# A change to a kernel

A Trainium2 kernel in raw Bass. Each change is traced through the code before it is run; then its result is given, and at the end why.

## The inputs

The reference program's inputs, by name, type and shape:

~~~text
x: float32 [2, 256, 128]
ctx_1024: float32 [2, 512, 128]
g_xattn: float32 [1]
g_ffn: float32 [1]
L0_xattn_Wq1: float32 [128, 512]
L0_xattn_Wk1: float32 [128, 512]
L0_xattn_Wv1: float32 [128, 512]
L0_xattn_Wk2: float32 [128, 512]
L0_xattn_Wv2: float32 [128, 512]
L0_xattn_Wo: float32 [512, 128]
L0_xattn_bo: float32 [128]
L0_ffn_gate_w: float32 [128, 8]
L0_ffn_gate_b: float32 [8]
L0_ffn_w1: float32 [8, 128, 512]
L0_ffn_b1: float32 [8, 512]
L0_ffn_w2: float32 [8, 512, 128]
L0_ffn_b2: float32 [8, 128]
L0_ffn_ws1: float32 [128, 512]
L0_ffn_bs1: float32 [512]
L0_ffn_ws2: float32 [512, 128]
L0_ffn_bs2: float32 [128]
~~~

## The kernel

This version passes the check below. Parts that the changes do not touch are left out, as marked.

~~~python
from contextlib import ExitStack
from math import log
import concourse.bass as bass
from concourse import mybir
F32 = mybir.dt.float32
F16 = mybir.dt.float16
ALU = mybir.AluOpType
ACT = mybir.ActivationFunctionType
AX_X = mybir.AxisListType.X
P = 128
B = 2
T1 = 256
T2 = 512
D = 128
HEADS = 8
DH = 64
INNER = HEADS * DH
PAIRS = HEADS // 2
KEYS = T1 + T2
KT = KEYS // P
QT = T1 // P
NT = B * QT
NH = B * HEADS
E = 8
NE = E + 1
HID = 512
HC = HID // P
NW = 6
WK2, WK1, WQ, WV2, WV1, WO = range(NW)
RING = 7
EORDER = [E] + list(range(E))
EPS = 1e-5
S_ACTV = 64.0
S_W = 1024.0
S_SCORE = S_ACTV * S_ACTV
SHIFT_ROW = S_SCORE
P_SCALE = S_ACTV
SHIFT_P = log(P_SCALE) * DH ** 0.5
NONE = -3.0e38
PICKED = 3.0e38
KT2 = 2
UPP = KT // KT2
NPAIR = B * PAIRS
NU = NPAIR * UPP
RINGP = 7
RINGE = 3
CHUNK0 = -(UPP + 1)
DOUBLE0 = 13
FFN0 = NU
NF = B * NE
STEPS = FFN0 + NF + 4
BIAS_STEP = 13
EARLY = 3
FSPLIT0 = FFN0 - EARLY
TAIL_O0, TAIL_O1, TAIL_WO, TAIL_X, TAIL_GATE, TAIL_COMB, TAIL_B2 = TAIL_STAGES = range(7)
TAIL_STEP = [dict(zip(TAIL_STAGES, (16, 17, 19, 22, 23, 25, 26))),
             dict(zip(TAIL_STAGES, (27, 27, 28, 30, 31, 33, 34)))]
def tail_of(s):
    return [(b, t) for b in range(B) for t in TAIL_STAGES if TAIL_STEP[b][t] == s]
def chunk_of(s):
    p, c = divmod(s - CHUNK0, UPP)
    return (p, c) if 0 <= p < NPAIR else None
def chunk_last(s):
    return chunk_of(s)[1] == 0 and s > CHUNK0
def shift_of(s):
    p, r = divmod(s + 1, UPP)
    return p if r == 0 and 0 <= p < NPAIR else None
def values_of(s):
    if s >= NU + 1:
        return NH - 2 + s - (NU + 1) if s <= NU + 2 else None
    p, r = divmod(s - (UPP + 2), UPP)
    return 2 * p + r if p >= 0 and r < 2 and p < NPAIR - 1 else None
PRE = [(("tc", 0), 0), (("tx", 0), 2), (("k", 0, 0), 4), (("q", 0), 6)]
LATE = {
    -4: [(("k", 0, 1), 2)],
    -3: [(("q", 1), 7)],
    -1: [(("v", 0, 0), 6)],
    0: [(("k", 0, 2), 4), (("q", 2), 7)],
    1: [(("v", 0, 1), 6), (("v", 0, 2), 7)],
    2: [(("v", 0, 3), 4), (("v", 0, 4), 5)],
    3: [(("v", 0, 5), 6), (("k", 0, 3), 4)],
    4: [(("q", 3), 7), (("tc", 1), 4)],
    5: [(("k", 1, 0), 4)],
    6: [(("k", 1, 1), 4)],
    7: [(("v", 1, 0), 7), (("v", 1, 1), 4)],
    8: [(("k", 1, 2), 4)],
    9: [(("v", 1, 2), 7), (("v", 1, 3), 4)],
    10: [(("k", 1, 3), 4)],
    11: [(("v", 1, 4), 7), (("v", 1, 5), 4)],
}
PLACED = PRE + [it for s in sorted(LATE) for it in LATE[s]]
ITEMS = [it for it, _ in PLACED]
BANK = [bank for _, bank in PLACED]
NI = len(ITEMS)
WARM_START, WARM_LAYERNORM = 14, 9
def late_items(s):
    n = len(PRE) + sum(len(LATE[r]) for r in LATE if r < s)
    return list(range(n, n + len(LATE.get(s, []))))
def banks_of(n):
    return {BANK[n], BANK[n] + 1} if ITEMS[n][0] == "k" else {BANK[n]}
def before(n, banks):
    return max([m + 1 for m in range(n) if banks_of(m) & set(banks)], default=0)
def items_ready(*items):
    return max(ITEMS.index(it) for it in items) + 1
SPLIT_BEFORE = {1: [WK2, WK1], 2: [WQ]}
SPLIT_ORDER = [WK2, WK1, WQ, WV2, WV1, WO]
BY_POOL = [WV2, WV1, WO]
SPLIT_AT = {w: sum(1 for v in SPLIT_ORDER[:SPLIT_ORDER.index(w) + 1] if v not in BY_POOL) for w in SPLIT_ORDER}
def score_buf(u):
    return 0 if u < DOUBLE0 else (u - DOUBLE0 + 1) % 2
def score_before(u):
    return max([v + 1 for v in range(u) if score_buf(v) == score_buf(u)], default=0)
LO_LAST = NU - 1
HB = 3
SHARED_LO = range(NF - 1, NF)
def shared(k):
    return sum(1 for m in SHARED_LO if m < k)
def hi_count(k):
    return k + shared(k)
def hid_parts(k):
    return [(0, HC // 2), (HC // 2, HC)] if k in SHARED_LO else [(0, HC)]
def plan_misc():
    uses = []
# ... lines 124 to 129 left out
MISC = plan_misc()
def block_kernel(nc, x, ctx_in, g_xattn, g_ffn, Wq1, Wk1, Wv1, Wk2, Wv2, Wo, bo,
                 gate_w, gate_b, w1, b1, w2, b2, ws1, bs1, ws2, bs2, out):
    stack = ExitStack()
    with stack:
        def sb(name, shape, dt):
            return stack.enter_context(nc.sbuf_tensor(name, shape, dt))
        def sem(name):
            return stack.enter_context(nc.semaphore(name))
        x_sb = sb("x_sb", [P, NT, D], F32)
        prob = sb("prob", [P, RINGE, 2 * KT2 * T1], F32)
        xT = sb("xT", [P, 2, B * T1], F16)
        cT = sb("cT", [P, 2, B * T2], F16)
# ... lines 143 to 158 left out
        ones_row = sb("ones_row", [P, P], F16)
        shift = sb("shift", [P, 2, T1], F16)
# ... lines 161 to 203 left out
        banks = stack.enter_context(nc.psum_tensor("banks", [P, 8, 512], F32))
        def span(first, n):
            return banks[:, first:first + 2, :].rearrange("p a n -> p (a n)")[:, 0:n]
        def units(u):
            first = 2 + 2 * score_buf(u)
            return banks[:, first:first + 2, :]
        o_ps = banks[:, 6, 0:QT * (DH + 1)].rearrange("p (q d) -> p q d", q=QT)
        misc = banks[:, 7, :]
        def tail_bank(b, s):
            return banks[:, 6, :] if (b, s) == (1, TAIL_O1) else misc
# ... lines 214 to 219 left out
        consts = sem("consts")
# ... lines 221 to 228 left out
        item_ps = sem("item_ps")
        item_hi, item_lo = sem("item_hi"), sem("item_lo")
# ... lines 231 to 234 left out
        shift_done = sem("shift_done")
# ... lines 236 to 261 left out
        def ring_a(w):
            n = SPLIT_ORDER.index(w)
            return ring[:, n // 2, n % 2, :]
        def ring_f(j):
            return ring[:, (3 + j) % RING]
        def wait_split(engine, w):
            if w in BY_POOL:
                engine.wait_ge(wp_lo, BY_POOL.index(w) + 1)
            else:
                engine.wait_ge(w_lo, SPLIT_AT[w])
        def ctx_cols(b, t):
            return slice(b * T2 + t * P, b * T2 + (t + 1) * P)
        def item_out(n):
            kind = ITEMS[n][0]
            return span(BANK[n], KEYS) if kind == "k" else banks[:, BANK[n], :]
# ... lines 277 to 279 left out
            def load_a(w):
                dst = ring_a(w)
                if w == WO:
                    sp.dma_start(dst.rearrange("p (c n) -> p c n", n=D),
                                 Wo.rearrange("(c p) n -> p c n", p=P)).then_inc(ld_w[w], 16)
                else:
                    sp.dma_start(dst, w_d[w]).then_inc(ld_w[w], 16)
# ... lines 287 to 324 left out
        def _(pool):
            n = 0
            def link(ins):
                nonlocal n
                n += 1
                ins.then_inc(pool_chain, 1)
                pool.wait_ge(pool_chain, n)
            nc.gpsimd.memset(c_mhalf[:, :], -0.5).then_inc(consts, 1)
            link(nc.gpsimd.memset(ident[:, :], 0.0))
            nc.gpsimd.affine_select(out=ident[:, :], in_=ident[:, :], compare_op=ALU.not_equal, fill=1.0,
                                    base=0, pattern=[[-1, P]], channel_multiplier=1).then_inc(consts, 1)
            pool.wait_ge(consts, 2)
            link(nc.gpsimd.memset(pick_q[:, :, :], 0.0))
            for half in range(2):
                link(nc.gpsimd.affine_select(out=pick_q[:, :, :], in_=pick_q[:, :, :], compare_op=ALU.not_equal,
                                             fill=1.0 / SHIFT_ROW, base=-DH * half, pattern=[[-1, QT], [0, P]],
                                             channel_multiplier=1))
            nc.gpsimd.memset(nmax[:, :, :], 0.0).then_inc(consts, 1)
            nc.gpsimd.memset(ones_row[:, :], SHIFT_ROW).then_inc(consts, 1)
            pool.wait_ge(var_ready, 1)
            nc.gpsimd.tensor_tensor(rstd[:, 0:NT], vare[:, 0:NT], c_mhalf[:, 0:NT], ALU.pow).then_inc(rstd_ready, 1)
            pool.wait_ge(rstd_ready, 1)
            nc.gpsimd.memset(v_hi[:, :, :, DH:DH + 1], S_ACTV).then_inc(consts, 1)
            link(nc.gpsimd.memset(c_sw[:, :], S_W))
            link(nc.gpsimd.memset(c_e[:, :], 2.718281828459045))
            nc.gpsimd.memset(logit[:, :, :], NONE).then_inc(consts, 1)
            nc.gpsimd.memset(pick8[:, :, :], NONE).then_inc(consts, 1)
            nc.gpsimd.memset(comb[:, :, :], 1.0).then_inc(consts, 1)
            def early_hi(j):
                pool.wait_ge(ld_f[j], 32)
                nc.gpsimd.tensor_tensor(wf[:, 0, EORDER[j], :, :].rearrange("p a n -> p (a n)"),
                                        ring_f(j).rearrange("p a n -> p (a n)"),
                                        c_sw[:, :].broadcast_to([P, 2 * 512]), ALU.mult).then_inc(e_hi, 1)
            def early_scaled(j):
                src = ring_f(j).rearrange("p a n -> p (a n)")
                pool.wait_ge(e_hi, j + 1)
                nc.gpsimd.tensor_tensor(src, src, c_sw[:, :].broadcast_to([P, 2 * 512]), ALU.mult).then_inc(e_scaled, 1)
            def early_lo(j):
                pool.wait_ge(e_scaled, j + 1)
                nc.gpsimd.tensor_tensor(wf[:, 1, EORDER[j], :, :].rearrange("p a n -> p (a n)"),
                                        ring_f(j).rearrange("p a n -> p (a n)"),
                                        wf[:, 0, EORDER[j], :, :].rearrange("p a n -> p (a n)"),
                                        ALU.subtract).then_inc(e_lo, 1)
            def lo_by_pool(w):
                n = BY_POOL.index(w)
                pool.wait_ge(wp_hi, n + 1)
                pool.wait_ge(wp_scaled, n + 1)
                nc.gpsimd.tensor_tensor(wa[:, 1, w, :], ring_a(w), wa[:, 0, w, :], ALU.subtract).then_inc(wp_lo, 1)
            def add_bias():
                pool.wait_ge(tanh_done, 1)
                pool.wait_ge(ld_bo, 16)
                link(nc.gpsimd.tensor_scalar(bo_sb[:, :], bo_sb[:, :], gates[:, 2:3], None, ALU.mult))
                pool.wait_ge(xn_ready, NT)
                for t in range(NT):
                    nc.gpsimd.tensor_tensor(x_sb[:, t, :], x_sb[:, t, :], bo_sb[:, :], ALU.add).then_inc(xb_done, 1)
# ... lines 380 to 385 left out
            def prob_lo(u):
                pool.wait_ge(ph_act, u + 1)
                nc.gpsimd.tensor_tensor(p_lo[:, u % RINGP, :, :].rearrange("p a n -> p (a n)"), prob[:, u % RINGE, :],
                                        p_hi[:, u % RINGP, :, :].rearrange("p a n -> p (a n)"),
                                        ALU.subtract).then_inc(pl_done, 1)
# ... lines 391 to 437 left out
        def _(act):
            def split_a(w):
                act.wait_ge(ld_w[w], 16)
                nc.scalar.activation(wa[:, 0, w, :], ring_a(w), ACT.Copy, scale=S_W).then_inc(w_hi, 1)
            def tanh_gates():
# ... lines 443 to 447 left out
                nc.scalar.activation(scales[:, 1:2], gates[:, 3:4], ACT.Copy, scale=1.0 / S_W).then_inc(scales_done, 1)
            def scaled_for_pool(w):
                act.wait_ge(ld_w[w], 16)
                nc.scalar.activation(wa[:, 0, w, :], ring_a(w), ACT.Copy, scale=S_W).then_inc(wp_hi, 1)
                act.wait_ge(wp_hi, BY_POOL.index(w) + 1)
                nc.scalar.activation(ring_a(w), ring_a(w), ACT.Copy, scale=S_W).then_inc(wp_scaled, 1)
            def item_of(n):
                item = ITEMS[n]
                for w in SPLIT_BEFORE.get(n, []):
                    split_a(w)
                act.wait_ge(item_ps, n + 1)
                src = item_out(n)
                kind = item[0]
                if kind == "tx":
                    dst, s = xT[:, 0, :], S_ACTV
                elif kind == "tc":
                    dst, s = cT[:, 0, item[1] * T2:(item[1] + 1) * T2], S_ACTV
                elif kind == "k":
                    _, b, p = item
                    dst, s = k_nat[:, 0, b, p, :], 1.0 / S_W
                elif kind == "q":
                    dst, s = q_nat[:, 0, :, item[1], :], 1.0 / S_W
                    src = src.rearrange("p (b n) -> p b n", b=B)
                else:
                    _, b, t = item
                    dst, s = v_hi[:, b * KT + t, :, 0:DH], 1.0 / S_W
                    src = src.rearrange("p (h d) -> p h d", d=DH)
                nc.scalar.activation(dst, src, ACT.Copy, scale=s).then_inc(item_hi, 1)
            for n in range(len(PRE)):
                if n == 2:
                    tanh_gates()
                item_of(n)
            scaled_for_pool(WV2)
            def exp_unit(u):
                act.wait_ge(score_ps, u + 1)
                if u >= RINGE:
                    act.wait_ge(pl_done, u - RINGE + 1)
                nc.scalar.activation(prob[:, u % RINGE, :], units(u).rearrange("p a n -> p (a n)"), ACT.Exp,
                                     scale=DH ** -0.5 / S_SCORE).then_inc(exp_done, 1)
            def make_hi(u):
                act.wait_ge(exp_done, u + 1)
                if u >= RINGP:
                    act.wait_ge(pv_ps, 2 * QT * ((u - RINGP) // UPP + 1))
                nc.scalar.activation(p_hi[:, u % RINGP, :, :].rearrange("p a n -> p (a n)"), prob[:, u % RINGE, :],
                                     ACT.Copy).then_inc(ph_act, 1)
            def normal_rows(b):
                act.wait_ge(rstd_ready, 2 + b)
                for t in range(QT * b, QT * b + QT):
                    nc.scalar.activation(xn[:, t, :], acc[:, t, :], ACT.Identity, bias=away[:, 1, t:t + 1],
                                         scale=rstd[:, NT + t:NT + t + 1]).then_inc(xn_ready, 1)
            def combine(b):
                act.wait_ge(gate_sum, b + 1)
                tiles = slice(QT * b, QT * b + QT)
                for t in range(QT * b, QT * b + QT):
                    nc.scalar.activation(comb[:, t, 0:E], first[:, t, :], ACT.Identity,
                                         scale=gtop[:, t, 0:1]).then_inc(comb_part, 1)
                act.wait_ge(comb_part, QT * (b + 1))
                nc.scalar.activation(comb_s[:, tiles, :], comb[:, tiles, :], ACT.Identity,
                                     scale=scales[:, 1:2]).then_inc(comb_ready, 1)
            for i in range(CHUNK0, STEPS):
                items = late_items(i)
                if i == -2:
                    scaled_for_pool(WV1)
                if i == -1:
                    scaled_for_pool(WO)
                for b in range(B):
                    if i == TAIL_STEP[b][TAIL_X]:
                        normal_rows(b)
                    if i == TAIL_STEP[b][TAIL_COMB]:
                        combine(b)
                for b, s in tail_of(i - 1):
                    if s in (TAIL_O0, TAIL_O1):
                        act.wait_ge(misc_ps, MISC[(s, b)] + 1)
                        t = QT * b + s
                        nc.scalar.activation(oT[:, 0, t, :], tail_bank(b, s), ACT.Copy,
                                             scale=S_ACTV).then_inc(misc_hi, 1)
                    if s == TAIL_X:
                        act.wait_ge(misc_ps, MISC[(s, b)] + 1)
                        nc.scalar.activation(x2h[:, 0, b * T1:(b + 1) * T1], misc[:, 0:T1], ACT.Copy,
                                             scale=S_ACTV).then_inc(misc_hi, 1)
                if 0 <= i < NU:
                    exp_unit(i)
                for n in items[0:1]:
                    item_of(n)
                if 0 <= i < NU:
                    make_hi(i)
                for n in items[1:]:
                    item_of(n)
                k = i - FFN0
                if 0 <= k < NF:
                    e = EORDER[k % NE]
                    if k < 2:
                        act.wait_ge(pl_done, NU - 2 + k)
                    else:
                        act.wait_ge(hl_done, k - 1)
                        if shared(k - 1) > 0:
                            act.wait_ge(hd_done, shared(k - 1))
                    for c in range(HC):
                        act.wait_ge(h_ps, HC // 2 * k + c // 2 + 1)
                        nc.scalar.activation(hid[:, k % 2, c * T1:(c + 1) * T1],
                                             span(2 * (k % 2), HC * T1)[:, c * T1:(c + 1) * T1], ACT.Gelu,
                                             bias=b1T[:, e * HC + c:e * HC + c + 1],
                                             scale=1.0 / (S_ACTV * S_W)).then_inc(gelu_done, 1)
                j = i - FSPLIT0
                if EARLY <= j < NE:
# ... lines 553 to 555 left out
        def _(dve):
            n_chain = 0
            n_mhi = 0
            def mark(ins):
                nonlocal n_chain
                n_chain += 1
                ins.then_inc(dve_chain, 1)
            def settle():
                dve.wait_ge(dve_chain, n_chain)
            def link(ins):
                mark(ins)
                settle()
            def row_statistics(src, first, tiles):
                for t in range(tiles):
                    mark(nc.vector.bn_stats(stats[:, first + t, :], src[:, t, :]))
                settle()
                for t in range(tiles):
                    last = nc.vector.bn_aggr(mv[:, first + t, :], stats[:, first + t, :])
                    if first > 0 and t == tiles - 1:
                        last.then_inc(var_ready, 1)
                    else:
                        mark(last)
                settle()
                if first > 0:
                    return
                nc.vector.tensor_scalar(vare[:, first:first + tiles], mv[:, first:first + tiles, 1], EPS, None,
                                        ALU.add).then_inc(var_ready, 1)
            def normalise_rows(src, first, tiles, phase):
                dve.wait_ge(rstd_ready, phase)
                for t in range(tiles):
                    nc.vector.tensor_scalar(xn[:, (first + t) % NT, :], src[:, t, :], mv[:, first + t, 0:1],
                                            rstd[:, first + t:first + t + 1], ALU.subtract,
                                            ALU.mult).then_inc(xn_ready, 1)
            def split_a(w):
                dve.wait_ge(w_hi, SPLIT_AT[w])
                nc.vector.scalar_tensor_tensor(out=wa[:, 1, w, :], in0=ring_a(w), scalar=S_W, in1=wa[:, 0, w, :],
                                               op0=ALU.mult, op1=ALU.subtract).then_inc(w_lo, 1)
            def item_of(n):
                item = ITEMS[n]
                if item[0] == "tx":
                    normalise_rows(x_sb, 0, NT, 1)
                for w in SPLIT_BEFORE.get(n, []):
                    split_a(w)
                dve.wait_ge(item_hi, n + 1)
                src = item_out(n)
                kind = item[0]
                if kind == "tx":
                    dst, hi, s = xT[:, 1, :], xT[:, 0, :], S_ACTV
                elif kind == "tc":
                    cols = slice(item[1] * T2, (item[1] + 1) * T2)
                    dst, hi, s = cT[:, 1, cols], cT[:, 0, cols], S_ACTV
                elif kind == "k":
                    _, b, p = item
                    dst, hi, s = k_nat[:, 1, b, p, :], k_nat[:, 0, b, p, :], 1.0 / S_W
                elif kind == "q":
                    dst, hi, s = q_nat[:, 1, :, item[1], :], q_nat[:, 0, :, item[1], :], 1.0 / S_W
                    src = src.rearrange("p (b n) -> p b n", b=B)
                else:
                    t = item[1] * KT + item[2]
                    dst, hi, s = v_lo[:, t, :, :], v_hi[:, t, :, 0:DH], 1.0 / S_W
                    src = src.rearrange("p (h d) -> p h d", d=DH)
                nc.vector.scalar_tensor_tensor(out=dst, in0=src, scalar=s, in1=hi, op0=ALU.mult,
                                               op1=ALU.subtract).then_inc(item_lo, 1)
# ... lines 619 to 621 left out
            for n in range(len(PRE)):
                item_of(n)
            def part_max(p, c):
                dve.wait_ge(max_ps, UPP * p + c + 1)
                if c < QT:
                    src, dst = banks[:, 0:2, :], part[:, p % 2, 0, :, c]
                else:
                    src, dst = banks[:, 0:2, :].rearrange("p h (q n) -> p h q n", q=QT), part[:, p % 2, 1, :, :]
                nc.vector.tensor_reduce(dst, src, AX_X, ALU.max).then_inc(part_done, 1)
            def whole_max(p):
                if p == 0:
                    dve.wait_ge(consts, 4)
                dve.wait_ge(part_done, UPP * (p + 1))
                nc.vector.tensor_reduce(nmax[:, p % 2, :].rearrange("p (h n) -> p h n", h=2)[:, :, 0:QT],
                                        part[:, p % 2, :, :, :].rearrange("p a h q -> p h q a"), AX_X, ALU.max,
                                        negate=True).then_inc(nmax_done, 1)
            def shift_out(p):
                dve.wait_ge(shift_ps, p + 1)
                if p >= 2:
                    dve.wait_ge(score_ps, UPP * (p - 1))
                nc.vector.scalar_tensor_tensor(
                    out=shift[:, p % 2, :].rearrange("p (q n) -> p q n", q=QT),
                    in0=banks[:, 0, 0:P].unsqueeze(1).broadcast_to([P, QT, P]), scalar=SHIFT_P * SHIFT_ROW,
                    in1=pick_q[:, :, :], op0=ALU.add, op1=ALU.mult).then_inc(shift_done, 1)
            def reciprocals(j):
                dve.wait_ge(pv_ps, QT * (j + 1))
                mark(nc.vector.reciprocal(rsum[:, j, :], o_ps[:, :, DH]))
            def normalise(j):
                b, h = divmod(j, HEADS)
                settle()
                nc.vector.tensor_tensor(o_sb[:, QT * b:QT * b + QT, h * DH:(h + 1) * DH], o_ps[:, :, 0:DH],
                                        rsum[:, j, :].unsqueeze(2).broadcast_to([P, QT, DH]),
                                        ALU.mult).then_inc(o_done, 1)
            def lo_of_misc(dst, hi, n, src=misc):
                nc.vector.scalar_tensor_tensor(out=dst, in0=src[:, 0:n], scalar=S_ACTV, in1=hi, op0=ALU.mult,
                                               op1=ALU.subtract).then_inc(misc_done, 1)
            def tail_first(b, s):
                tiles = slice(QT * b, QT * b + QT)
                if s == TAIL_COMB:
                    dve.wait_ge(gate_done, b + 1)
                    link(nc.vector.tensor_reduce(gsum[:, tiles], first[:, tiles, :], AX_X, ALU.add))
                    nc.vector.reciprocal(gtop[:, tiles, 0], gsum[:, tiles]).then_inc(gate_sum, 1)
            def tail(b, s):
                nonlocal n_mhi
                tiles = slice(QT * b, QT * b + QT)
                cols = slice(b * T1, (b + 1) * T1)
                dve.wait_ge(misc_ps, MISC[(s, b)] + 1)
                if s in (TAIL_O0, TAIL_O1, TAIL_X):
                    n_mhi += 1
                    dve.wait_ge(misc_hi, n_mhi)
                if s in (TAIL_O0, TAIL_O1):
                    t = QT * b + s
                    lo_of_misc(oT[:, 1, t, :], oT[:, 0, t, :], INNER, tail_bank(b, s))
                elif s == TAIL_WO:
                    dve.wait_ge(xb_done, NT)
                    dve.wait_ge(scales_done, 2)
                    nc.vector.scalar_tensor_tensor(
                        out=acc[:, tiles, :].rearrange("p t d -> p (t d)"), in0=misc[:, 0:QT * D],
                        scalar=scales[:, 0:1], in1=x_sb[:, tiles, :].rearrange("p t d -> p (t d)"),
                        op0=ALU.mult, op1=ALU.add).then_inc(misc_done, 1)
                    dve.wait_ge(misc_done, MISC[(s, b)] + 1)
                    row_statistics(acc[:, tiles, :], NT + QT * b, QT)
                elif s == TAIL_X:
                    link(nc.vector.tensor_copy(x2T[:, cols], misc[:, 0:T1]))
                    lo_of_misc(x2h[:, 1, cols], x2h[:, 0, cols], T1)
                elif s == TAIL_GATE:
                    nc.vector.tensor_tensor(logit[:, tiles, 0:E], misc[:, 0:QT * E].rearrange("p (t e) -> p t e", e=E),
                                            gb[:, :].unsqueeze(1).broadcast_to([P, QT, E]),
                                            ALU.add).then_inc(misc_done, 1)
                    dve.wait_ge(misc_done, MISC[(s, b)] + 1)
                    for t in range(QT * b, QT * b + QT):
                        mark(nc.vector.max(top8[:, t, :], logit[:, t, 0:E]))
                    settle()
                    link(nc.vector.tensor_reduce(pick8[:, tiles, 0:2], top8[:, tiles, 0:2].unsqueeze(3), AX_X, ALU.max))
                    for t in range(QT * b, QT * b + QT):
                        last = nc.vector.match_replace(marked[:, t, :], pick8[:, t, :], logit[:, t, :], PICKED)
                        if t < QT * b + QT - 1:
                            mark(last)
                    last.then_inc(pick_done, 1)
                elif s == TAIL_COMB:
                    nc.vector.tensor_copy(combT[:, cols], misc[0:NE, 0:T1]).then_inc(misc_done, 1)
                elif s == TAIL_B2:
                    nc.vector.scalar_tensor_tensor(
                        out=acc[:, tiles, :].rearrange("p t d -> p (t d)"), in0=misc[:, 0:QT * D],
                        scalar=gates[:, 3:4], in1=acc[:, tiles, :].rearrange("p t d -> p (t d)"),
                        op0=ALU.mult, op1=ALU.add).then_inc(misc_done, 1)
                    dve.wait_ge(misc_done, MISC[(s, b)] + 1)
            def last_lo(u):
                dve.wait_ge(ph_act, u + 1)
                nc.vector.tensor_tensor(p_lo[:, u % RINGP, :, :].rearrange("p a n -> p (a n)"), prob[:, u % RINGE, :],
                                        p_hi[:, u % RINGP, :, :].rearrange("p a n -> p (a n)"),
                                        ALU.subtract).then_inc(pd_done, 1)
            for i in range(CHUNK0, STEPS):
                if i - 1 == LO_LAST:
                    last_lo(LO_LAST)
                k = i - FFN0 - 1
                if 0 <= k < NF:
                    if k >= HB:
                        dve.wait_ge(y_ps, k - HB + 1)
                    for c0, c1 in hid_parts(k):
                        dve.wait_ge(gelu_done, HC * k + c1)
                        cols = slice(c0 * T1, c1 * T1)
                        nc.vector.tensor_copy(hid_hi[:, k % HB, cols], hid[:, k % 2, cols]).then_inc(hh_done, 1)
                    if k in SHARED_LO:
                        dve.wait_ge(hh_done, hi_count(k + 1))
                        nc.vector.tensor_tensor(hid_lo[:, k % HB, cols], hid[:, k % 2, cols],
                                                hid_hi[:, k % HB, cols], ALU.subtract).then_inc(hd_done, 1)
                if shift_of(i) is not None:
                    shift_out(shift_of(i))
                if chunk_of(i) is not None and not chunk_last(i):
                    p, c = chunk_of(i)
                    part_max(p, c)
                    if c == UPP - 1:
                        whole_max(p)
                for b, s in tail_of(i - 1):
                    tail(b, s)
                for b, s in tail_of(i):
                    tail_first(b, s)
                if values_of(i) is not None:
                    reciprocals(values_of(i))
                    normalise(values_of(i))
                for n in late_items(i):
                    item_of(n)
                if chunk_of(i) is not None and chunk_last(i):
                    part_max(*chunk_of(i))
                k = i - FFN0 - 3
                if 0 <= k < NF:
                    b, e = k // NE, EORDER[k % NE]
                    dve.wait_ge(y_ps, k + 1)
                    if k % NE == 0:
                        dve.wait_ge(comb_ready, b + 1)
                    for t in range(QT):
                        if k >= 1:
                            dve.wait_ge(y_done, QT * (k - 1) + t + 1)
                        nc.vector.scalar_tensor_tensor(
                            out=acc[:, QT * b + t, :], in0=banks[:, 4 + k % 2, t * D:(t + 1) * D],
                            scalar=comb_s[:, QT * b + t, e:e + 1], in1=acc[:, QT * b + t, :],
                            op0=ALU.mult, op1=ALU.add).then_inc(y_done, 1)
                j = i - FSPLIT0 - 1
                if EARLY <= j < NE:
                    dve.wait_ge(f_hi, j - EARLY + 1)
                    e = EORDER[j]
                    nc.vector.scalar_tensor_tensor(
# ... lines 765 to 768 left out
                if i == BIAS_STEP:
                    dve.wait_ge(misc_ps, MISC[("b1", 0)] + 1)
                    nc.vector.tensor_copy(b1T[:, :], misc[:, 0:NE * HC]).then_inc(misc_done, 1)
        @block.tensor
        def _(pe):
            def three(dst, w, a, start=True, stop=True):
                nc.tensor.matmul(dst, w[0], a[0], start=start, stop=False)
                nc.tensor.matmul(dst, w[0], a[1], start=False, stop=False)
                return nc.tensor.matmul(dst, w[1], a[0], start=False, stop=stop)
            def w_pair(w, cols):
                return wa[:, 0, w, cols], wa[:, 1, w, cols]
            def x_pair(cols):
                return xT[:, 0, cols], xT[:, 1, cols]
            def c_pair(cols):
                return cT[:, 0, cols], cT[:, 1, cols]
            def keep_warm(n, bank):
                for _ in range(n):
                    nc.tensor.matmul(banks[:, bank, 0:256], zeros[:, 0:P], zeros[:, :],
                                     start=True, stop=True)
            pe.wait_ge(zeros_ready, 1)
            keep_warm(WARM_START, 6)
            pe.wait_ge(consts, 2)
            def read_out(n):
                if n > 0:
                    pe.wait_ge(item_lo, n)
            def item_of(n):
                item = ITEMS[n]
                kind = item[0]
                dst = item_out(n)
                read_out(before(n, banks_of(n)))
                if kind == "tx":
                    keep_warm(WARM_LAYERNORM, 6)
                    for t in range(NT):
                        pe.wait_ge(xn_ready, t + 1)
                        last = nc.tensor.transpose(dst[:, t * P:(t + 1) * P], xn[:, t, :], ident[:, :])
                elif kind == "tc":
                    b = item[1]
                    pe.wait_ge(ld_ctx[b], 16)
                    for t in range(T2 // P):
                        last = nc.tensor.transpose(dst[:, t * P:(t + 1) * P], ctx_sb[b][:, t, :],
                                                   ident[:, :])
                elif kind == "k":
                    _, b, p = item
                    pair = slice(p * P, (p + 1) * P)
                    wait_split(pe, WK2)
                    pe.wait_ge(item_lo, ITEMS.index(("tc", b)) + 1)
                    three(dst[:, 0:T2], w_pair(WK2, pair), c_pair(slice(b * T2, (b + 1) * T2)))
                    wait_split(pe, WK1)
                    pe.wait_ge(item_lo, ITEMS.index(("tx", 0)) + 1)
                    last = three(dst[:, T2:KEYS], w_pair(WK1, pair), x_pair(slice(b * T1, (b + 1) * T1)))
                elif kind == "q":
                    p = item[1]
                    wait_split(pe, WQ)
                    last = three(dst, w_pair(WQ, slice(p * P, (p + 1) * P)), x_pair(slice(0, B * T1)))
                else:
                    _, b, t = item
                    if t < T2 // P:
                        wait_split(pe, WV2)
                        pe.wait_ge(item_lo, ITEMS.index(("tc", b)) + 1)
                        last = three(dst, c_pair(ctx_cols(b, t)), w_pair(WV2, slice(0, INNER)))
                    else:
                        wait_split(pe, WV1)
                        at = b * T1 + (t - T2 // P) * P
                        last = three(dst, x_pair(slice(at, at + P)), w_pair(WV1, slice(0, INNER)))
                last.then_inc(item_ps, 1)
            for n in range(len(PRE)):
                item_of(n)
            def q_of(p, half, hl, cols):
                b, pp = divmod(p, PAIRS)
                return q_nat[DH * half:DH * half + DH, hl, b, pp, cols]
            def k_of(p, half, hl, cols):
                b, pp = divmod(p, PAIRS)
                return k_nat[DH * half:DH * half + DH, hl, b, pp, cols]
            def max_chunk(p, c):
                b, pp = divmod(p, PAIRS)
                if c == 0:
                    pe.wait_ge(item_hi, items_ready(("k", b, pp), ("q", pp)))
                    if p == 0:
                        read_out(before(NI, [0, 1]))
                    else:
                        pe.wait_ge(shift_done, p)
                else:
                    pe.wait_ge(part_done, UPP * p + c)
                if c < QT:
                    for half in range(2):
                        last = nc.tensor.matmul(banks[:, half, :], q_of(p, half, 0, slice(c * P, c * P + P)),
                                                k_of(p, half, 0, slice(0, T2)), start=True, stop=True)
                else:
                    for q in range(QT):
                        for half in range(2):
                            last = nc.tensor.matmul(banks[:, half, q * T1:(q + 1) * T1],
                                                    q_of(p, half, 0, slice(q * P, q * P + P)),
                                                    k_of(p, half, 0, slice(T2, KEYS)), start=True, stop=True)
                last.then_inc(max_ps, 1)
            def shift_row(p):
                pe.wait_ge(nmax_done, p + 1)
                nc.tensor.transpose(banks[:, 0, 0:P], nmax[:, p % 2, :], ident[:, :]).then_inc(shift_ps, 1)
            def scores(u):
                p, third = divmod(u, UPP)
                b, pp = divmod(p, PAIRS)
                if score_before(u) > 0:
                    pe.wait_ge(exp_done, score_before(u))
                else:
                    read_out(before(NI, [2 + 2 * score_buf(u), 3 + 2 * score_buf(u)]))
                if third == 0:
                    pe.wait_ge(item_lo, items_ready(("k", b, pp), ("q", pp)))
                dst = units(u)
                every = slice(0, T1)
                for n in range(KT2):
                    t = KT2 * third + n
                    keys = slice(t * P, (t + 1) * P)
                    cols = slice(n * T1, (n + 1) * T1)
                    for half in range(2):
                        nc.tensor.matmul(dst[:, half, cols], k_of(p, half, 0, keys), q_of(p, half, 0, every),
                                         start=True, stop=False)
                    for half in range(2):
                        nc.tensor.matmul(dst[:, half, cols], k_of(p, half, 1, keys), q_of(p, half, 0, every),
                                         start=False, stop=False)
                    for half in range(2):
                        nc.tensor.matmul(dst[:, half, cols], k_of(p, half, 0, keys), q_of(p, half, 1, every),
                                         start=False, stop=False)
                    if u == 0 and n == 0:
                        pe.wait_ge(consts, 5)
                    if third == 0 and n == 0:
                        pe.wait_ge(shift_done, p + 1)
                    for half in range(2):
                        rows = slice(DH * half, DH * half + DH)
                        last = nc.tensor.matmul(dst[:, half, cols], ones_row[rows, :], shift[rows, p % 2, :],
                                                start=False, stop=True)
                last.then_inc(score_ps, 1)
            def bank7_free(use):
                if MISC[use] == 0:
                    read_out(before(NI, [7]))
                else:
                    pe.wait_ge(misc_done, MISC[use])
            def values(j):
                p, half = divmod(j, 2)
                b, h = divmod(j, HEADS)
                if j == 0:
                    read_out(before(NI, [6]))
                else:
                    pe.wait_ge(o_done, j)
                if h == 0:
                    pe.wait_ge(item_lo, items_ready(*[("v", b, t) for t in range(KT)]))
                for q in range(QT):
                    for t in range(KT):
                        u = UPP * p + t // KT2
                        if half == 0 and q == 0 and t % KT2 == 0:
                            if u == LO_LAST:
                                pe.wait_ge(pd_done, 1)
                            else:
                                pe.wait_ge(pl_done, u + 1)
                        cols = slice(t % KT2 * T1 + q * P, t % KT2 * T1 + q * P + P)
                        vh, vl = v_hi[:, b * KT + t, h, :], v_lo[:, b * KT + t, h, :]
                        ph, pl = p_hi[:, u % RINGP, half, cols], p_lo[:, u % RINGP, half, cols]
                        nc.tensor.matmul(o_ps[:, q, :], ph, vh, start=(t == 0), stop=False, skip_group_check=True)
                        nc.tensor.matmul(o_ps[:, q, 0:DH], ph, vl, start=False, stop=False, skip_group_check=True)
                        last = nc.tensor.matmul(o_ps[:, q, :], pl, vh, start=False, stop=(t == KT - 1),
                                                skip_group_check=True)
                    last.then_inc(pv_ps, 1)
            def tail(b, s):
                if (b, s) != (1, TAIL_O1):
                    bank7_free((s, b))
                if s in (TAIL_O0, TAIL_O1):
                    pe.wait_ge(o_done, HEADS * (b + 1))
                    for c in range(INNER // P):
                        last = nc.tensor.transpose(tail_bank(b, s)[:, c * P:(c + 1) * P],
                                                   o_sb[:, QT * b + s, c * P:(c + 1) * P], ident[:, :])
                elif s == TAIL_WO:
                    wait_split(pe, WO)
                    for q in range(QT):
                        t = QT * b + q
                        for c in range(INNER // P):
                            cols = slice(c * P, (c + 1) * P)
                            last = three(misc[:, q * D:(q + 1) * D], (oT[:, 0, t, cols], oT[:, 1, t, cols]),
                                         w_pair(WO, cols), start=(c == 0), stop=(c == INNER // P - 1))
                elif s == TAIL_X:
                    pe.wait_ge(xn_ready, NT + QT * (b + 1))
                    for q in range(QT):
                        last = nc.tensor.transpose(misc[:, q * P:(q + 1) * P], xn[:, QT * b + q, :], ident[:, :])
                elif s == TAIL_GATE:
                    pe.wait_ge(ld_rows, 96)
                    for q in range(QT):
                        at = b * T1 + q * P
                        last = nc.tensor.matmul(misc[:, q * E:(q + 1) * E], x2T[:, at:at + P], gw[:, :],
                                                start=True, stop=True)
                elif s == TAIL_COMB:
                    pe.wait_ge(comb_ready, b + 1)
                    for q in range(QT):
                        last = nc.tensor.transpose(misc[0:NE, q * P:(q + 1) * P], comb[:, QT * b + q, :],
                                                   ident[:, :])
                else:
                    for q in range(QT):
                        at = b * T1 + q * P
                        last = nc.tensor.matmul(misc[:, q * D:(q + 1) * D], combT[:, at:at + P], b2_rows[:, :],
                                                start=True, stop=True)
                last.then_inc(misc_ps, 1)
            for i in range(CHUNK0, STEPS):
                if 0 <= i < NU:
                    scores(i)
                if shift_of(i) is not None:
                    shift_row(shift_of(i))
                if chunk_of(i) is not None and not chunk_last(i):
                    max_chunk(*chunk_of(i))
                k = i - FFN0
                if 0 <= k < NF:
                    b, e = k // NE, EORDER[k % NE]
                    if k == 0:
                        pe.wait_ge(shift_done, NPAIR)
                    if k == 1:
                        pe.wait_ge(exp_done, NU)
                    if k >= 2:
                        pe.wait_ge(gelu_done, HC * (k - 1))
                    if k < EARLY:
                        pe.wait_ge(e_lo, k + 1)
                    elif k < NE:
                        pe.wait_ge(f_lo, k - EARLY + 1)
                    if k % NE == 0:
                        pe.wait_ge(misc_done, MISC[(TAIL_X, b)] + 1)
                    tok = slice(b * T1, (b + 1) * T1)
                    for c in range(HC):
                        cols = slice(c * P, (c + 1) * P)
                        last = three(span(2 * (k % 2), HC * T1)[:, c * T1:(c + 1) * T1],
                                     (wf[:, 0, e, 0, cols], wf[:, 1, e, 0, cols]),
                                     (x2h[:, 0, tok], x2h[:, 1, tok]))
                        if c % 2 == 1:
                            last.then_inc(h_ps, 1)
                if values_of(i) is not None:
                    values(values_of(i))
                for n in late_items(i):
                    item_of(n)
                if chunk_of(i) is not None and chunk_last(i):
                    max_chunk(*chunk_of(i))
                k = i - FFN0 - 2
                if 0 <= k < NF:
                    e = EORDER[k % NE]
                    pe.wait_ge(hl_done, k + 1)
                    if k >= 2:
                        pe.wait_ge(y_done, QT * (k - 1))
                    for q in range(QT):
                        for c in range(HC):
                            if q == 0 and c == HC // 2 and k in SHARED_LO:
                                pe.wait_ge(hd_done, shared(k) + 1)
                            at = c * T1 + q * P
                            cols = slice(c * P, (c + 1) * P)
                            last = three(banks[:, 4 + k % 2, q * D:(q + 1) * D],
                                         (hid_hi[:, k % HB, at:at + P], hid_lo[:, k % HB, at:at + P]),
                                         (wf[:, 0, e, 1, cols], wf[:, 1, e, 1, cols]),
                                         start=(c == 0), stop=(c == HC - 1))
                    last.then_inc(y_ps, 1)
                if i == BIAS_STEP:
                    pe.wait_ge(ld_rows, 96)
                    bank7_free(("b1", 0))
                    nc.tensor.transpose(misc[:, 0:NE * HC], b1_rows[:, :],
                                        ident[0:NE * HC, 0:NE * HC]).then_inc(misc_ps, 1)
                for b, s in tail_of(i):
                    tail(b, s)
_INS = ['x', 'ctx_1024', 'g_xattn', 'g_ffn', 'L0_xattn_Wq1', 'L0_xattn_Wk1', 'L0_xattn_Wv1', 'L0_xattn_Wk2',
        'L0_xattn_Wv2', 'L0_xattn_Wo', 'L0_xattn_bo', 'L0_ffn_gate_w', 'L0_ffn_gate_b', 'L0_ffn_w1', 'L0_ffn_b1',
        'L0_ffn_w2', 'L0_ffn_b2', 'L0_ffn_ws1', 'L0_ffn_bs1', 'L0_ffn_ws2', 'L0_ffn_bs2']
_OUTS = [((B, T1, D), 'float32')]
def kernel(**inputs):
# ... lines 1031 to 1033 left out
    from concourse.bass_utils import run_bass_kernel_spmd as _run
    nc = _bacc.Bacc("TRN2", target_bir_lowering=False, num_devices=1)
    arrays, args = {}, []
    for name in _INS:
        a = _np.ascontiguousarray(inputs[name])
        arrays[f"in_{name}_dram"] = a
        args.append(nc.dram_tensor(f"in_{name}_dram", a.shape, _mybir.dt.from_np(a.dtype), kind="ExternalInput").ap())
    for i, (shape, dtype) in enumerate(_OUTS):
        dt = _mybir.dt.from_np(_np.dtype(dtype))
        args.append(nc.dram_tensor(f"out_{i}_dram", shape, dt, kind="ExternalOutput").ap())
# ... lines 1044 to 1048 left out
~~~

## The check

Each version is built for the chip and then run in the instruction-level simulator with its race detector on. The run must end, and the outputs must be finite and agree with the reference within bounds. A version can fail by a data race, a semaphore race, a deadlock, NaN or inf, wrong values, a read of memory that it has not written, or a refusal by the build. The simulator fills memory that was never written with NaN and refuses most reads of bytes that still belong to an earlier tile.

## Change 1, to the kernel above

~~~diff
--- before.py
+++ after.py
@@ -44,8 +44,8 @@
 NU = NPAIR * UPP
 RINGP = 7
 RINGE = 3
-CHUNK0 = -(UPP + 1)
-DOUBLE0 = 13
+CHUNK0 = -UPP
+DOUBLE0 = 15
 FFN0 = NU
 NF = B * NE
 STEPS = FFN0 + NF + 4
@@ -60,8 +60,6 @@
 def chunk_of(s):
     p, c = divmod(s - CHUNK0, UPP)
     return (p, c) if 0 <= p < NPAIR else None
-def chunk_last(s):
-    return chunk_of(s)[1] == 0 and s > CHUNK0
 def shift_of(s):
     p, r = divmod(s + 1, UPP)
     return p if r == 0 and 0 <= p < NPAIR else None
@@ -72,30 +70,35 @@
     return 2 * p + r if p >= 0 and r < 2 and p < NPAIR - 1 else None
 PRE = [(("tc", 0), 0), (("tx", 0), 2), (("k", 0, 0), 4), (("q", 0), 6)]
 LATE = {
-    -4: [(("k", 0, 1), 2)],
-    -3: [(("q", 1), 7)],
+    -3: [(("k", 0, 1), 4)],
+    -2: [(("q", 1), 7)],
     -1: [(("v", 0, 0), 6)],
-    0: [(("k", 0, 2), 4), (("q", 2), 7)],
-    1: [(("v", 0, 1), 6), (("v", 0, 2), 7)],
-    2: [(("v", 0, 3), 4), (("v", 0, 4), 5)],
-    3: [(("v", 0, 5), 6), (("k", 0, 3), 4)],
-    4: [(("q", 3), 7), (("tc", 1), 4)],
-    5: [(("k", 1, 0), 4)],
-    6: [(("k", 1, 1), 4)],
+    0: [(("v", 0, 1), 6), (("v", 0, 2), 7)],
+    1: [(("k", 0, 2), 4)],
+    2: [(("q", 2), 7), (("v", 0, 3), 6)],
+    3: [(("v", 0, 4), 6), (("v", 0, 5), 7)],
+    4: [(("k", 0, 3), 4)],
+    5: [(("q", 3), 7), (("tc", 1), 4)],
+    6: [(("k", 1, 0), 4)],
     7: [(("v", 1, 0), 7), (("v", 1, 1), 4)],
-    8: [(("k", 1, 2), 4)],
+    8: [(("k", 1, 1), 4)],
     9: [(("v", 1, 2), 7), (("v", 1, 3), 4)],
-    10: [(("k", 1, 3), 4)],
+    10: [(("k", 1, 2), 4)],
     11: [(("v", 1, 4), 7), (("v", 1, 5), 4)],
+    12: [(("k", 1, 3), 4)],
 }
 PLACED = PRE + [it for s in sorted(LATE) for it in LATE[s]]
 ITEMS = [it for it, _ in PLACED]
 BANK = [bank for _, bank in PLACED]
 NI = len(ITEMS)
-WARM_START, WARM_LAYERNORM = 14, 9
+WARM_START, WARM_LAYERNORM, WARM_STEP = 14, 9, (2, 4, 5)
 def late_items(s):
     n = len(PRE) + sum(len(LATE[r]) for r in LATE if r < s)
     return list(range(n, n + len(LATE.get(s, []))))
+def items_at(s):
+    if s >= 0:
+        return late_items(s)
+    return [n for r in range(CHUNK0, 0) for n in late_items(r)] if s == -1 else []
 def banks_of(n):
     return {BANK[n], BANK[n] + 1} if ITEMS[n][0] == "k" else {BANK[n]}
 def before(n, banks):
@@ -505,11 +508,6 @@
                 nc.scalar.activation(comb_s[:, tiles, :], comb[:, tiles, :], ACT.Identity,
                                      scale=scales[:, 1:2]).then_inc(comb_ready, 1)
             for i in range(CHUNK0, STEPS):
-                items = late_items(i)
-                if i == -2:
-                    scaled_for_pool(WV1)
-                if i == -1:
-                    scaled_for_pool(WO)
                 for b in range(B):
                     if i == TAIL_STEP[b][TAIL_X]:
                         normal_rows(b)
@@ -527,11 +525,11 @@
                                              scale=S_ACTV).then_inc(misc_hi, 1)
                 if 0 <= i < NU:
                     exp_unit(i)
-                for n in items[0:1]:
-                    item_of(n)
-                if 0 <= i < NU:
                     make_hi(i)
-                for n in items[1:]:
+                if i == -1:
+                    scaled_for_pool(WV1)
+                    scaled_for_pool(WO)
+                for n in late_items(i):
                     item_of(n)
                 k = i - FFN0
                 if 0 <= k < NF:
@@ -726,13 +724,13 @@
                         dve.wait_ge(hh_done, hi_count(k + 1))
                         nc.vector.tensor_tensor(hid_lo[:, k % HB, cols], hid[:, k % 2, cols],
                                                 hid_hi[:, k % HB, cols], ALU.subtract).then_inc(hd_done, 1)
-                if shift_of(i) is not None:
-                    shift_out(shift_of(i))
-                if chunk_of(i) is not None and not chunk_last(i):
+                if chunk_of(i) is not None:
                     p, c = chunk_of(i)
                     part_max(p, c)
                     if c == UPP - 1:
                         whole_max(p)
+                if shift_of(i) is not None:
+                    shift_out(shift_of(i))
                 for b, s in tail_of(i - 1):
                     tail(b, s)
                 for b, s in tail_of(i):
@@ -740,10 +738,8 @@
                 if values_of(i) is not None:
                     reciprocals(values_of(i))
                     normalise(values_of(i))
-                for n in late_items(i):
+                for n in items_at(i):
                     item_of(n)
-                if chunk_of(i) is not None and chunk_last(i):
-                    part_max(*chunk_of(i))
                 k = i - FFN0 - 3
                 if 0 <= k < NF:
                     b, e = k // NE, EORDER[k % NE]
@@ -874,27 +870,25 @@
                     pe.wait_ge(item_lo, items_ready(("k", b, pp), ("q", pp)))
                 dst = units(u)
                 every = slice(0, T1)
-                for n in range(KT2):
-                    t = KT2 * third + n
-                    keys = slice(t * P, (t + 1) * P)
-                    cols = slice(n * T1, (n + 1) * T1)
-                    for half in range(2):
-                        nc.tensor.matmul(dst[:, half, cols], k_of(p, half, 0, keys), q_of(p, half, 0, every),
-                                         start=True, stop=False)
-                    for half in range(2):
-                        nc.tensor.matmul(dst[:, half, cols], k_of(p, half, 1, keys), q_of(p, half, 0, every),
-                                         start=False, stop=False)
-                    for half in range(2):
-                        nc.tensor.matmul(dst[:, half, cols], k_of(p, half, 0, keys), q_of(p, half, 1, every),
-                                         start=False, stop=False)
-                    if u == 0 and n == 0:
-                        pe.wait_ge(consts, 5)
-                    if third == 0 and n == 0:
-                        pe.wait_ge(shift_done, p + 1)
-                    for half in range(2):
-                        rows = slice(DH * half, DH * half + DH)
-                        last = nc.tensor.matmul(dst[:, half, cols], ones_row[rows, :], shift[rows, p % 2, :],
-                                                start=False, stop=True)
+                tiles = [(n, half, slice(n * T1, (n + 1) * T1), slice((KT2 * third + n) * P, (KT2 * third + n + 1) * P))
+                         for n in range(KT2) for half in range(2)]
+                for n, half, cols, keys in tiles:
+                    nc.tensor.matmul(dst[:, half, cols], k_of(p, half, 0, keys), q_of(p, half, 0, every),
+                                     start=(n == 0), stop=False)
+                for n, half, cols, keys in tiles:
+                    nc.tensor.matmul(dst[:, half, cols], k_of(p, half, 1, keys), q_of(p, half, 0, every),
+                                     start=False, stop=False)
+                for n, half, cols, keys in tiles:
+                    nc.tensor.matmul(dst[:, half, cols], k_of(p, half, 0, keys), q_of(p, half, 1, every),
+                                     start=False, stop=False)
+                if u == 0:
+                    pe.wait_ge(consts, 5)
+                if third == 0:
+                    pe.wait_ge(shift_done, p + 1)
+                for n, half, cols, keys in tiles:
+                    rows = slice(DH * half, DH * half + DH)
+                    last = nc.tensor.matmul(dst[:, half, cols], ones_row[rows, :], shift[rows, p % 2, :],
+                                            start=False, stop=(n == KT2 - 1))
                 last.then_inc(score_ps, 1)
             def bank7_free(use):
                 if MISC[use] == 0:
@@ -964,11 +958,11 @@
                                                 start=True, stop=True)
                 last.then_inc(misc_ps, 1)
             for i in range(CHUNK0, STEPS):
+                if i % UPP == UPP - 1 and chunk_of(i) is not None:
+                    max_chunk(*chunk_of(i))
                 if 0 <= i < NU:
                     scores(i)
-                if shift_of(i) is not None:
-                    shift_row(shift_of(i))
-                if chunk_of(i) is not None and not chunk_last(i):
+                if i % UPP != UPP - 1 and chunk_of(i) is not None:
                     max_chunk(*chunk_of(i))
                 k = i - FFN0
                 if 0 <= k < NF:
@@ -995,10 +989,15 @@
                             last.then_inc(h_ps, 1)
                 if values_of(i) is not None:
                     values(values_of(i))
-                for n in late_items(i):
-                    item_of(n)
-                if chunk_of(i) is not None and chunk_last(i):
-                    max_chunk(*chunk_of(i))
+                if i < 0:
+                    for n in late_items(i):
+                        item_of(n)
+                    keep_warm(WARM_STEP[i - CHUNK0], 2)
+                if shift_of(i) is not None:
+                    shift_row(shift_of(i))
+                if i >= 0:
+                    for n in late_items(i):
+                        item_of(n)
                 k = i - FFN0 - 2
                 if 0 <= k < NF:
                     e = EORDER[k % NE]
~~~

### Trace

1. The diff, hunk by hunk.
 - Constants: `CHUNK0` goes from -(UPP+1) to -UPP and `DOUBLE0` from 13 to 15. With KEYS = 768, KT = 6 and KT2 = 2, UPP = 3, NPAIR = 8, NU = 24 and CHUNK0 = -3.
 - `chunk_last` is removed.
 - `LATE` is reordered with new banks. `WARM_STEP` and `items_at` are new.
 - ACT: `scaled_for_pool(WV1)` and `(WO)` both sit at i = -1; `make_hi` follows `exp_unit` directly; all items come after it.
 - DVE: `part_max`/`whole_max` now precede `shift_out`; items use `items_at`.
 - PE scores: order regrouped over both n, `start=(n == 0)`, `stop=(n == KT2 - 1)`, waits moved. Banks 2 to 5.
 - PE loop: the c = 2 chunk precedes scores, `shift_row` follows values, `keep_warm` goes on bank 2.

2. Item numbering. PRE is tc0=0, tx=1, k00=2, q0=3. Late: k01=4, q1=5, v00=6, v01=7, v02=8, k02=9, q2=10, v03=11, v04=12, v05=13, k03=14, q3=15, tc1=16, k10=17, v10=18, v11=19, k11=20, v12=21, v13=22, k12=23, v14=24, v15=25, k13=26. NI = 27 = 2 tc + 1 tx + 8 k + 4 q + 12 v, so none is lost. PE, ACT and DVE all run this order; the DVE list at -1 is `range(-3, 0)`, giving [4, 5, 6], and nothing at -3 or -2.

3. Does delaying DVE items 4 to 6 deadlock the prologue? PE, i = -3: `max_chunk(0,0)` needs item_hi 4 and item_lo 1; item 4 on banks 4,5 needs item_lo 3; the warm matmuls wait for nothing. i = -2: `max_chunk(0,1)` needs part_done 1; item 5 on bank 7 has no predecessor. i = -1: `max_chunk(0,2)` needs part_done 2; item 6 on bank 6 needs item_lo 4 and wp_lo 1; `shift_row(0)` needs nmax_done 1. DVE has item_lo = 4 from PRE, then runs three `part_max`, `whole_max(0)` and `shift_out(0)` (shift_ps 1), then items 4 to 6. No PE wait before `shift_row(0)` asks for item_lo above 4, so the chain moves.

4. ACT at i = -1 runs both `scaled_for_pool` before item 6. Item 6 on PE needs wp_lo 1, the WV2 part, scaled before the loop. WV1 (wp_lo 2) is first used by v04 at step 3. ACT waits only on `ld_w` and its own increments here. The Pool's main loop is left out; its wp waits still count in order WV2, WV1, WO.

5. `keep_warm(WARM_STEP[i - CHUNK0], 2)`: indices 0, 1, 2 for i = -3, -2, -1. Bank 2 was last read for tx, item 1. Is that read over? PE item k00 executed `pe.wait_ge(item_lo, ITEMS.index(("tx", 0)) + 1)`, that is 2, and DVE's increment follows ACT's item_hi. No other item names bank 2 or 3, k01 having moved to 4. `scores(0)` follows on the same queue; the Trainium skill states that matmul PSUM writes land in issue order.

6. Banks of late items. Step 0: v01 on bank 6 waits 7, v02 on 7 waits 6. Step 1: k02 on 4,5 waits 5. Step 2: q2 on 7 waits 9, v03 on 6 waits 8. Step 3: v04 waits 12, v05 waits 11. Step 5: q3 waits 14, tc1 on 4 waits 15. Step 6: k10 waits 17, tc1 itself. Step 8: k11 waits 20 (v11). Step 12: k13 waits 26. Each value is produced by DVE in an earlier step, except none: tc1 and q3 share a step but not a bank. `read_out` computes these from `before`, so the new banks are covered.

7. `DOUBLE0 = 15`: units 0 to 14 use banks 2,3, unit 15 banks 4,5, unit 16 banks 2,3. `scores(15)` has `score_before` 0, so it waits `read_out(27)`; k13 is read by DVE at step 12. `scores(16)` waits exp_done 15, `scores(17)` exp_done 16. Unit 23 is on 4,5; FFN k = 1 waits exp_done 24 before y at k = 0 writes bank 4. This stays ordered.

8. Operand readiness. `max_chunk(p,0)` is at step 3p-3: p=1 needs item_hi 6 at step 0; p=2 needs 11 at step 3 (q2 from step 2); p=3 needs 16 at step 6 (q3 from step 5); p=7 needs 27 at step 18. `scores` with u = 3p comes three steps later and needs the same item_lo counts. All producers precede. Values(0) at step 5 needs item_lo 13 for bank 6 and 14 for the batch; step 3 gives both. Values(8) at step 17 needs 26, reached at step 11. The first misc use at step 13 needs 25 for bank 7, also step 11.

9. Banks 0,1 in the new loop order. Step 2 on PE: `max_chunk(1,2)` waits part_done 5; `scores(2)` waits exp_done 2; `shift_row(1)` waits nmax_done 2; then items. DVE step 2: `part_max(1,2)`, `whole_max(1)`, `shift_out(1)` waiting shift_ps 2, then items. Step 3 on PE: `scores(3)` waits shift_done 2, `max_chunk(2,0)` the same. So `shift_out` has read bank 0 before PE overwrites it, and max chunks alternate through part_done. Last: step 20 gives (7,2) and shift 7; step 23 has no chunk, which the guard catches.

10. Could values before `shift_row` make a cycle? At step 5 PE runs `values(0)`, then `shift_row(2)`, while DVE holds at `shift_out(2)`. `values(0)` needs pl_done 3 and item_lo 14, both independent of DVE step 5. At step 8 `values(2)` needs o_done 2, from DVE step 6. At step 17 o_done 8 comes from step 15, where `values_of(15)` is 7. No cycle.

11. Ring buffers. `shift_out(2)` waits score_ps 3, so shift slot 0 is free. `part_max(p,0)` now follows `shift_out(p-1)`, whose shift_ps wait already implies the earlier `whole_max` finished. ACT `make_hi(7)` waits pv_ps 4, given by values(1) at PE step 6; that step waits nothing from ACT step 7. `make_hi(10)` waits 8, from step 9. These hold.

12. Score accumulation. Per half there is one bank. Order: (n0,h0) start, (n0,h1) start, (n1,h0) and (n1,h1) without start. The Trainium skill says that a first_mm matmul clears the written-bits of the whole 2 KiB bank on the written quadrants, and a matmul without it overwrites where the bit is clear. M = 128, so all four quadrants clear. Columns 256:512 are overwritten by n = 1, then both accumulate three more products. Does any later start clear n = 0? None: `start=(n == 0)` occurs only in the first pass. For u = 16 a stale bank is cleared the same way. The halves use different row groups and different banks, so row tiles do not meet in one bank.

13. The group check is not shown: `values` passes `skip_group_check=True` and scores do not. Here each bank opens once and its final matmul has `stop=(n == KT2 - 1)`; no second start arrives while it is open. A check tracked by columns rather than by bank could object; the Trainium skill does not say, so a small doubt remains.

14. Removed names. `chunk_last` has no remaining printed use; the Pool loop and `plan_misc` are partly left out. The moved waits for consts 5 and shift_done p+1 still precede the first `ones_row`/`shift` matmul of the pair.

15. Weighing: no wait cycle, unread bank or uncovered read was found. The riskiest new access is the n = 1 score matmul without its own start, covered by `start=(n == 0)` on the same bank just before it. The forecast is that the run finishes with correct values; the residual risk is a group check.

Verdict before the run: it passes the check (chance of passing: 84 in 100).

### Result

The version passed the check. It also gave the right result on a Trainium2 chip.

## Why change 1 passed

A near version failed with a data race:

~~~text
PsumBankConflict: PSUM bank conflict (core 0): Activation READ(banks) and the earlier PE WRITE(banks) both use PSUM bank 5, partitions 0-31, and nothing orders them: the earlier instruction is PE instruction #56 and engine Activation is only synchronized with PE instructions through #48.
Prior Instruction I-1256 :  PE Matmult out=[dt.float32@banks_set+2560:[[4096, 128], [1, 256]]] in=[dt.float16@zeros_set:[[256, 128], [1, 256]], dt.float16@zeros_set:[[256, 128], [1, 128]]] start_tensor_calc=True stop_tensor_calc=True tile_size=(128, 128) tile_position=(0, 0) 
[cut]
~~~

From that version to this one:

~~~diff
--- before.py
+++ after.py
@@ -92,5 +92,5 @@
 BANK = [bank for _, bank in PLACED]
 NI = len(ITEMS)
-WARM_START, WARM_LAYERNORM, WARM_STEP = 14, 9, 8
+WARM_START, WARM_LAYERNORM, WARM_STEP = 14, 9, (2, 4, 5)
 def late_items(s):
     n = len(PRE) + sum(len(LATE[r]) for r in LATE if r < s)
@@ -993,5 +993,5 @@
                     for n in late_items(i):
                         item_of(n)
-                    keep_warm(WARM_STEP, 5)
+                    keep_warm(WARM_STEP[i - CHUNK0], 2)
                 if shift_of(i) is not None:
                     shift_row(shift_of(i))
~~~

The place most likely to break is the added `keep_warm` burst: it writes a PSUM bank with `start=True`, waits for nothing and increments nothing, right after `late_items(i)` on PE. So its bank must have no reader still to come. `keep_warm(WARM_STEP[i - CHUNK0], 2)` names bank 2, whose only item is tx. Item k00 has already run `pe.wait_ge(item_lo, ITEMS.index(("tx", 0)) + 1)`, and DVE's `item_lo` follows its wait on `item_hi`, so both reads are over. `scores(0)` rewrites bank 2 later on the same queue.

The near version wrote bank 5. At i = -3 that follows k01 on banks 4 and 5, which ACT reads after `item_ps`. The message has ACT synchronized through PE #48 and the conflicting write, with `zeros` operands, at #56. The gap of 8 equals `WARM_STEP = 8`, so the reader is likely k01's `item_of`. The burst's 256 columns of bank 5 are exactly `dst[:, T2:KEYS]`, so it would also zero that result (values not run).

The rule comes from the message, and the Trainium skill agrees: two engines on one bank and quadrant must be ordered, because accesses that meet there raise a collision error. The regrouped scores hold because `start=(n == 0)` opens each bank once.

The trace in hindsight. The forecast was right. Step 5 decided it: it asked whether bank 2 was free and closed on k00's wait for item_lo 2, the same place where the near version failed with bank 5. The bank waits in step 6, the unit banks in step 7, the chunk order in step 9 and the ring counts in step 11 recount as written. Step 13's doubt about the group check is settled: the run accepted the shared start. The chip's right result fits step 12's use of the written-bits rule. Step 8's claim about the first misc use leans on `plan_misc`, and step 4 on the Pool's main loop, both left out.

To carry over. When warm-up matmuls that wait for nothing are added between PE items, list the last reader of their bank and find the earlier PE wait that covers it; a bank just filled by the preceding item is still to be read by another engine.
